# Four-stage graph network: GINE, attention, spline and PNA layers with layernorm

A Trainium2 kernel in Tile, and a series of changes to it. Each change is traced through the code, then its result is given.

The kernel sorts the edges twice on chip, by `dst` and by `src`, with one-hot matmuls that give each edge its place, and GpSimd scatters write the sorted records to `drec` and `srec`. Each message layer then walks `NB` blocks: GpSimd gathers node rows, TensorE flips them, and VectorE runs `tensor_tensor_scan` along four edge chunks, reset at segment starts by the `keep` mask. The node phases gather the last row of each segment, add the chunk ends and normalise into `x_sb`; the last stage gathers and merges the ends in each of five PNA layers and normalises once after them. Accesses to SBUF, PSUM and the DRAM tables are tracked, so readers wait for the writers they overlap, except inside groups declared free of dependence. The check's graph has 6250 nodes and 200704 padded edges, so `NT` is 52, `NG` 13, `NB` 98 and `C` 50176; an SBUF partition has about 208 KiB to use.

## The inputs

The reference program's inputs, by name, type and shape:

~~~text
x: float32 [6250, 32]
src: int32 [200000]
dst: int32 [200000]
edge_attr_16: float32 [200000, 16]
edge_attr_2: float32 [200000, 2]
edge_attr_32: float32 [200000, 32]
L0_gnn_eps: float32 [1]
L1_gnn_beta: float32 [1]
L2_gnn_weight: float32 [25, 32, 32]
L2_gnn_root_weight: float32 [32, 32]
L2_gnn_bias: float32 [32]
L3_gnn_edge_W: float32 [5, 16, 8]
L3_gnn_edge_b: float32 [5, 8]
L3_gnn_pre_W: float32 [5, 4, 24, 8]
L3_gnn_pre_b: float32 [5, 4, 8]
L3_gnn_post_W: float32 [5, 4, 32, 8]
L3_gnn_post_b: float32 [5, 4, 8]
L3_gnn_lin_W: float32 [5, 32, 32]
L3_gnn_lin_b: float32 [5, 32]
~~~

## The kernel

This version passes the check below.

~~~python
from contextlib import ExitStack
import concourse.bass as bass
import concourse.tile as tile
from concourse import mybir
from concourse._compat import with_exitstack
F32 = mybir.dt.float32
BF16 = mybir.dt.bfloat16
I32 = mybir.dt.int32
U8 = mybir.dt.uint8
AF = mybir.ActivationFunctionType
OP = mybir.AluOpType
AX = mybir.AxisListType
PSUM = bass.MemoryType.PSUM
P = 128
F = 32
T = 4
LAYERS = 5
K = 5
BLK = 2048
COL = 512
BIG = 1.5e38
DREC = F + 16 + 2
SREC = 4
W_PRE, W_POST, W_LIN, W_POB = 0, 256, 768, 896
W_COLS = 897
@with_exitstack
def kernel_body(
    ctx: ExitStack,
    tc: tile.TileContext,
    x: bass.AP,
    src: bass.AP,
    dst: bass.AP,
    ea16: bass.AP,
    ea2: bass.AP,
    ea32: bass.AP,
    eps: bass.AP,
    beta: bass.AP,
    l2_w: bass.AP,
    l2_root: bass.AP,
    l2_bias: bass.AP,
    l3_w: bass.AP,
    l3_ew: bass.AP,
    l3_pe: bass.AP,
    l3_eb: bass.AP,
    l3_rows: bass.AP,
    out: bass.AP,
):
    nc = tc.nc
    NP = x.shape[0]
    N = out.shape[0]
    NT = NP // P
    NG = NT // 4
    EP = src.shape[0]
    NB = EP // BLK
    C = EP // 4
    SUB = BLK // P
    HALF = SUB // 2
    assert NT % 4 == 0 and HALF * NT <= 512
    drec = tc.dram_tile([EP, DREC], F32, name="drec")
    srec = tc.dram_tile([EP, SREC], F32, name="srec")
    ea16t = tc.dram_tile([NB, 64, COL], F32, name="ea16t")
    xtab = tc.dram_tile([NP, F], F32, name="xtab")
    ntab = tc.dram_tile([NP, 2 * F], F32, name="ntab")
    keeps = {k: tc.dram_tile([EP + NP, 1], F32, name=f"keep_{k}") for k in "ds"}
    keeps_b = {k: tc.dram_tile([EP, 1], U8, name=f"keepb_{k}") for k in "ds"}
    tab_sum = tc.dram_tile([EP + 1, F], F32, name="tab_sum")
    tab_soft = tc.dram_tile([EP + 1, F + 2], F32, name="tab_soft")
    tab_pna = tc.dram_tile([EP + 1, 2 * F], F32, name="tab_pna")
    const = ctx.enter_context(tc.tile_pool(name="const", bufs=1))
    diff = const.tile([P, P], I32, name="diff")
    nc.gpsimd.iota(diff, pattern=[[1, P]], base=0, channel_multiplier=-1)
    ident = const.tile([P, P], F32, name="ident")
    nc.vector.tensor_scalar(ident, diff, 0.0, None, op0=OP.is_equal)
    before = const.tile([P, P], F32, name="before")
    nc.vector.tensor_scalar(before, diff, 0.0, None, op0=OP.is_gt)
    before_b = const.tile([P, P], BF16, name="before_b")
    nc.vector.tensor_copy(before_b, before)
    ones = const.tile([P, P], F32, name="ones")
    nc.vector.memset(ones, 1.0)
    ones_b = const.tile([P, 64], BF16, name="ones_b")
    nc.vector.memset(ones_b, 1.0)
    zero1 = const.tile([P, 1], F32, name="zero1")
    nc.vector.memset(zero1, 0.0)
    lane_i = const.tile([P, 1], I32, name="lane_i")
    nc.gpsimd.iota(lane_i, pattern=[[0, 1]], base=0, channel_multiplier=1)
    lane = const.tile([P, 1], F32, name="lane")
    nc.vector.tensor_copy(lane, lane_i)
    row_i = const.tile([P, P], I32, name="row_i")
    nc.gpsimd.iota(row_i, pattern=[[1, P]], base=0, channel_multiplier=0)
    grp_p = const.tile([P, 1], I32, name="grp_p")
    nc.vector.tensor_single_scalar(grp_p, lane_i, 5, op=OP.logical_shift_right)
    grp_c = const.tile([P, P], I32, name="grp_c")
    nc.vector.tensor_single_scalar(grp_c, row_i, 5, op=OP.logical_shift_right)
    grp_pf = const.tile([P, 1], F32, name="grp_pf")
    nc.vector.tensor_copy(grp_pf, grp_p)
    same32 = const.tile([P, P], F32, name="same32")
    nc.vector.tensor_scalar(same32, grp_c, grp_pf, None, op0=OP.is_equal)
    grp_h = const.tile([P, 1], I32, name="grp_h")
    nc.vector.tensor_single_scalar(grp_h, lane_i, 4, op=OP.logical_shift_right)
    grp_hf = const.tile([P, 1], F32, name="grp_hf")
    nc.vector.tensor_copy(grp_hf, grp_h)
    same16 = const.tile([64, P], F32, name="same16")
    nc.vector.tensor_scalar(same16, grp_c[:64], grp_hf[:64], None, op0=OP.is_equal)
    knots = const.tile([P, K + 2], F32, name="knots")
    for k in range(K):
        nc.vector.memset(knots[:, k:k + 1], -float(k))
    nc.vector.memset(knots[:, K:K + 1], 1.0)
    nc.vector.memset(knots[:, K + 1:K + 2], 1e-5 * 2.0 ** -20)
    one_c, eps_c = knots[:, K:K + 1], knots[:, K + 1:K + 2]
    node_f = const.tile([P, NT], F32, name="node_f")
    nc.gpsimd.iota(node_f, pattern=[[P, NT]], base=0, channel_multiplier=1,
                   allow_small_or_imprecise_dtypes=True)
    blank = const.tile([1, 2 * F], F32, name="blank")
    nc.vector.memset(blank, 0.0)
    blank_soft = const.tile([1, F + 2], F32, name="blank_soft")
    nc.vector.memset(blank_soft[:, :F + 1], 0.0)
    nc.vector.memset(blank_soft[:, F + 1:], -BIG)
    blank_pna = const.tile([1, 2 * F], F32, name="blank_pna")
    nc.vector.memset(blank_pna[:, :F], 0.0)
    nc.vector.memset(blank_pna[:, F:], -BIG)
    nc.sync.dma_start(tab_sum[EP:EP + 1, :], blank[:, :F])
    nc.sync.dma_start(tab_soft[EP:EP + 1, :], blank_soft)
    nc.sync.dma_start(tab_pna[EP:EP + 1, :], blank_pna)
    def spread(name, ap, n):
        t = const.tile([P, n], F32, name=name)
        nc.sync.dma_start(t, bass.AP(tensor=ap.tensor, offset=ap.offset, ap=[[0, P], [1, n]]))
        return t
    eps_t = spread("eps_t", eps, 1)
    beta_t = spread("beta_t", beta, 1)
    bias_t = spread("bias_t", l2_bias, F)
    x_sb = const.tile([P, NT, F], F32, name="x_sb")
    nc.sync.dma_start(x_sb, x.rearrange("(t p) f -> p t f", p=P))
    xtab_v = xtab.rearrange("(t p) f -> p t f", p=P)
    ntab_v = ntab.rearrange("(t p) f -> p t f", p=P)
    src_ix = const.tile([P, NB, 4, 4], I32, name="src_ix")
    def bc(ap, shape):
        return ap.to_broadcast(shape)
    def counting_sort(tag, key, other, words, table, fill):
        cnt = const.tile([P, NT], F32, name=f"cnt_{tag}")
        last = const.tile([P, NT], I32, name=f"last_{tag}")
        over = const.tile([P, 3, NT], F32, name=f"over_{tag}")
        nover = const.tile([P, 3, NT], F32, name=f"nover_{tag}")
        with ExitStack() as c2:
            hold = c2.enter_context(tc.tile_pool(name=f"sort_{tag}", bufs=1))
            work = c2.enter_context(tc.tile_pool(name=f"sortw_{tag}", bufs=2))
            key_i = hold.tile([P, NB, SUB], I32, name="key_i")
            other_i = hold.tile([P, NB, SUB], I32, name="other_i")
            for t, a in ((key_i, key), (other_i, other)):
                nc.sync.dma_start(t, a.rearrange("(b p i) -> p b i", p=P, i=SUB))
            lo_i = hold.tile([P, NB, SUB], I32, name="lo_i")
            nc.vector.tensor_single_scalar(lo_i, key_i, P - 1, op=OP.bitwise_and)
            hi_i = hold.tile([P, NB, SUB], I32, name="hi_i")
            nc.vector.tensor_single_scalar(hi_i, key_i, 7, op=OP.logical_shift_right)
            def one_hots(b):
                lo = work.tile([P, SUB, P], BF16, name="oh_lo")
                nc.vector.tensor_tensor(lo, bc(row_i[:, None, :], [P, SUB, P]),
                                        bc(lo_i[:, b, :, None], [P, SUB, P]), OP.is_equal)
                hi = work.tile([P, SUB, NT], BF16, name="oh_hi")
                nc.vector.tensor_tensor(hi, bc(row_i[:, None, :NT], [P, SUB, NT]),
                                        bc(hi_i[:, b, :, None], [P, SUB, NT]), OP.is_equal)
                return lo, hi
            begin = hold.tile([P, NT], F32, name="begin")
            with tc.tile_pool(name=f"hist_{tag}", bufs=1, space=PSUM) as ps:
                hist = ps.tile([P, NT], F32, name="hist")
                for b in range(NB):
                    lo, hi = one_hots(b)
                    for i in range(SUB):
                        nc.tensor.matmul(hist, lo[:, i, :], hi[:, i, :],
                                         start=(b == 0 and i == 0),
                                         stop=(b == NB - 1 and i == SUB - 1))
                nc.vector.tensor_copy(cnt, hist)
                below = ps.tile([P, NT], F32, name="below")
                nc.tensor.matmul(below, before, cnt, start=True, stop=True)
                total = ps.tile([P, NT], F32, name="total")
                nc.tensor.matmul(total, ones, cnt, start=True, stop=True)
                upto = hold.tile([P, NT], F32, name="upto")
                nc.vector.tensor_tensor_scan(upto, ones[:, :NT], total, initial=0.0,
                                             op0=OP.mult, op1=OP.add)
                nc.vector.tensor_sub(upto, upto, total)
                nc.vector.tensor_add(begin, upto, below)
            end = hold.tile([P, NT], F32, name="end")
            nc.vector.tensor_add(end, begin, cnt)
            has = hold.tile([P, NT], F32, name="has")
            nc.vector.tensor_single_scalar(has, cnt, 0.0, op=OP.is_gt)
            tmp = hold.tile([P, NT], F32, name="tmp")
            nc.vector.tensor_single_scalar(tmp, end, -1.0 - EP, op=OP.add)
            nc.vector.tensor_mul(tmp, tmp, has)
            nc.vector.tensor_single_scalar(last, tmp, float(EP), op=OP.add)
            for k in range(3):
                edge = float((k + 1) * C)
                nc.vector.tensor_single_scalar(tmp, begin, edge, op=OP.is_lt)
                nc.vector.scalar_tensor_tensor(over[:, k], end, edge, tmp, op0=OP.is_gt, op1=OP.mult)
            nc.vector.tensor_scalar(nover, over, BIG, -BIG, op0=OP.mult, op1=OP.add)
            first = hold.tile([P, NT], I32, name="first")
            spare = hold.tile([P, NT], F32, name="spare")
            nc.vector.tensor_single_scalar(spare, node_f, float(EP), op=OP.add)
            nc.vector.tensor_sub(tmp, begin, spare)
            nc.vector.tensor_mul(tmp, tmp, has)
            nc.vector.tensor_add(first, tmp, spare)
            keep = keeps[tag]
            fillt = hold.tile([P, (EP + NP) // P], F32, name="fillt")
            nc.vector.memset(fillt, 1.0)
            nc.sync.dma_start(keep.rearrange("(p e) o -> p (e o)", p=P), fillt)
            for t in range(NT):
                s = nc.gpsimd.indirect_dma_start(
                    out=keep, out_offset=bass.IndirectOffsetOnAxis(ap=first[:, t:t + 1], axis=0),
                    in_=zero1, in_offset=None)
                tc.declare_no_dep(s.ins, group=f"keep_{tag}", reason="each node has its own element")
                tc.add_to_no_dep_group(f"keep_{tag}", s.ins)
            psum = c2.enter_context(tc.tile_pool(name=f"sortp_{tag}", bufs=2, space=PSUM))
            prev = begin
            for b in range(NB):
                krow = work.tile([P, BLK], I32, name="krow")
                nc.sync.dma_start(krow, bass.AP(tensor=key.tensor, offset=key.offset + b * BLK,
                                                ap=[[0, P], [1, BLK]]))
                rec = fill(work, b, key_i, other_i)
                lo, hi = one_hots(b)
                same = work.tile([P, SUB, P], BF16, name="same")
                nc.vector.tensor_tensor(same, krow.rearrange("p (q i) -> p i q", i=SUB),
                                        bc(key_i[:, b, :, None], [P, SUB, P]), OP.is_equal)
                nc.vector.tensor_mul(same, same, bc(before_b[:, None, :], [P, SUB, P]))
                nc.vector.tensor_single_scalar(krow, krow, P - 1, op=OP.bitwise_and)
                lo_t = work.tile([P, BLK], F32, name="lo_t")
                nc.vector.tensor_scalar(lo_t, krow, lane, None, op0=OP.is_equal)
                ph = psum.tile([P, 2, 512], F32, name="ph")
                for i in range(SUB):
                    c0 = (i % HALF) * NT
                    nc.tensor.matmul(ph[:, i // HALF, c0:c0 + NT], lo[:, i, :], hi[:, i, :],
                                     start=True, stop=True)
                run = work.tile([P, SUB, NT], F32, name="run", bufs=3)
                pp = psum.tile([P, 2, 512], F32, name="pp")
                for i in range(SUB):
                    c0 = (i % HALF) * NT
                    o = pp[:, i // HALF, c0:c0 + NT]
                    nc.tensor.matmul(o, lo_t[:, i::SUB], prev, start=True, stop=False)
                    nc.tensor.matmul(o, same[:, i, :], ones_b[:, :NT], start=False, stop=True)
                    nc.vector.tensor_add(run[:, i], prev, ph[:, i // HALF, c0:c0 + NT])
                    prev = run[:, i]
                pick = work.tile([P, SUB, NT], F32, name="pick")
                nc.vector.tensor_mul(pick.rearrange("p (a i) h -> p a (i h)", a=2),
                                     pp[:, :, :HALF * NT],
                                     hi.rearrange("p (a i) h -> p a (i h)", a=2))
                place = work.tile([P, SUB], F32, name="place")
                nc.vector.tensor_reduce(place, pick, AX.X, OP.add)
                place_i = work.tile([P, SUB], I32, name="place_i")
                nc.vector.tensor_copy(place_i, place)
                for i in range(SUB):
                    s = nc.gpsimd.indirect_dma_start(
                        out=table,
                        out_offset=bass.IndirectOffsetOnAxis(ap=place_i[:, i:i + 1], axis=0),
                        in_=rec[:, i, :], in_offset=None)
                    tc.declare_no_dep(s.ins, group=f"rec_{tag}", reason="places are a permutation")
                    tc.add_to_no_dep_group(f"rec_{tag}", s.ins)
        return cnt, last, over, nover
    def block_rows(ap, b):
        return ap[b * BLK:(b + 1) * BLK, :].rearrange("(p i) w -> p i w", i=SUB)
    def fill_d(work, b, key_i, other_i):
        a32 = work.tile([P, SUB, F], F32, name="a32")
        nc.sync.dma_start(a32, block_rows(ea32, b))
        a16 = work.tile([P, SUB, 16], F32, name="a16")
        nc.sync.dma_start(a16, block_rows(ea16, b))
        rec = work.tile([P, SUB, DREC], F32, name="rec", bufs=3)
        nc.scalar.copy(rec[:, :, :F], a32)
        nc.scalar.copy(rec[:, :, F:F + 16], a16)
        ri = rec.bitcast(I32)
        nc.scalar.copy(ri[:, :, F + 16], other_i[:, b])
        nc.scalar.copy(ri[:, :, F + 17], key_i[:, b])
        return rec
    def fill_s(work, b, key_i, other_i):
        rec = work.tile([P, SUB, SREC], F32, name="rec", bufs=3)
        a2 = work.tile([P, SUB, 2], F32, name="a2")
        nc.sync.dma_start(a2, block_rows(ea2, b))
        nc.scalar.copy(rec[:, :, :2], a2)
        ri = rec.bitcast(I32)
        nc.scalar.copy(ri[:, :, 2], other_i[:, b])
        nc.scalar.copy(ri[:, :, 3], key_i[:, b])
        return rec
    cnt_d, last_d, over_d, nover_d = counting_sort("d", dst, src, DREC, drec, fill_d)
    cnt_s, last_s, over_s, nover_s = counting_sort("s", src, dst, SREC, srec, fill_s)
    tc.strict_bb_all_engine_barrier()
    with tc.tile_pool(name="keeps", bufs=2) as pool:
        for tag in "ds":
            kf = pool.tile([P, EP // P], F32, name="kf")
            nc.sync.dma_start(kf, keeps[tag][:EP].rearrange("(p e) o -> p (e o)", p=P))
            kb = pool.tile([P, EP // P], U8, name="kb")
            nc.vector.tensor_copy(kb, kf)
            nc.sync.dma_start(keeps_b[tag].rearrange("(p e) o -> p (e o)", p=P), kb)
    mpool = ctx.enter_context(tc.tile_pool(name="mask", bufs=1))
    def load_keep(tag):
        keep = mpool.tile([P, C], U8, name="keep")
        for c in range(4):
            ap = keeps_b[tag][c * C:(c + 1) * C, :]
            nc.sync.dma_start(keep[c * F:(c + 1) * F, :],
                              bass.AP(tensor=ap.tensor, offset=ap.offset, ap=[[0, F], [1, C]]))
        return keep
    def rows_of(tab, b, w):
        return bass.AP(tensor=tab.tensor, offset=tab.offset + b * COL * w,
                       ap=[[4 * w, P], [C * w, 4], [1, 4 * w]])
    def gather(t, table, index):
        for j in range(4):
            for c in range(4):
                nc.gpsimd.indirect_dma_start(
                    out=t[:, j, c, :], out_offset=None, in_=table,
                    in_offset=bass.IndirectOffsetOnAxis(ap=index(c, j), axis=0))
    def flip_in(ps, of):
        for j in range(4):
            nc.tensor.transpose(ps[:, j::4], of(j), ident)
    def flip_out(pool, t):
        po = pool.tile([P, 4, P], F32, name="po")
        for j in range(4):
            nc.tensor.transpose(po[:, j, :], t[:, j::4], ident)
        return po.rearrange("p j (c f) -> p c j f", c=4)
    def resets(pool, keep, b):
        r = pool.tile([P, COL], F32, name="reset")
        nc.scalar.activation(r, keep[:, b * COL:(b + 1) * COL], AF.Copy, scale=BIG, bias=-BIG)
        return r
    def store_sum(work, ptr, tab, b, total):
        o = work.tile([P, 4, 4, F], F32, name="o")
        nc.scalar.copy(o, flip_out(ptr, total))
        nc.sync.dma_start(rows_of(tab, b, F), o.rearrange("p c j f -> p c (j f)"))
    def gather_last(t, tab, last):
        for i in range(NT):
            nc.gpsimd.indirect_dma_start(
                out=t[:, i, :], out_offset=None, in_=tab,
                in_offset=bass.IndirectOffsetOnAxis(ap=last[:, i:i + 1], axis=0))
    def chunk_ends(pool, tab, w):
        t = pool.tile([P, 3, w], F32, name="ends")
        nc.sync.dma_start(t, bass.AP(tensor=tab.tensor, offset=tab.offset + (C - 1) * w,
                                     ap=[[0, P], [C * w, 3], [1, w]]))
        return t
    def add_ends(pool, acc, over, ends):
        for k in range(3):
            t = pool.tile([P, NT, F], F32, name="t_end")
            nc.vector.tensor_mul(t, bc(over[:, k, :, None], [P, NT, F]),
                                 bc(ends[:, k, None, :], [P, NT, F]))
            nc.vector.tensor_add(acc, acc, t)
    def node_sums(pool, tab, last, over):
        s = pool.tile([P, NT, F], F32, name="sums")
        gather_last(s, tab, last)
        add_ends(pool, s, over, chunk_ends(pool, tab, F))
        return s
    def layernorm(pool, y):
        m = pool.tile([P, NT], F32, name="ln_m")
        nc.vector.tensor_reduce(m, y, AX.X, OP.add)
        nc.vector.tensor_single_scalar(m, m, 1.0 / F, op=OP.mult)
        nc.vector.tensor_sub(y, y, bc(m[:, :, None], [P, NT, F]))
        sq = pool.tile([P, NT, F], F32, name="ln_sq")
        nc.vector.tensor_mul(sq, y, y)
        v = pool.tile([P, NT], F32, name="ln_v")
        nc.vector.tensor_reduce(v, sq, AX.X, OP.add)
        nc.scalar.activation(v, v, AF.Sqrt, scale=2.0 ** -20 / F, bias=eps_c)
        nc.vector.tensor_single_scalar(v, v, 2.0 ** 10, op=OP.mult)
        nc.vector.reciprocal(v, v)
        nc.vector.tensor_mul(x_sb, y, bc(v[:, :, None], [P, NT, F]))
    def node_flip(pool, psum, t, name):
        r = pool.tile([P, NG * P], F32, name=name)
        for g0 in range(0, NG, 4):
            n = min(4, NG - g0)
            ps = psum.tile([P, 512], F32, name="pn")
            for g in range(n):
                a = 4 * (g0 + g)
                nc.tensor.transpose(ps[:, g * P:(g + 1) * P],
                                    t[:, a:a + 4, :].rearrange("p t f -> p (t f)"), ident)
            nc.scalar.copy(r[:, g0 * P:(g0 + n) * P], ps[:, :n * P])
        return r
    nc.sync.dma_start(xtab_v, x_sb)
    keep = load_keep("d")
    with ExitStack() as c2:
        dpool = c2.enter_context(tc.tile_pool(name="dix", bufs=1))
        dst_ix = dpool.tile([P, NB, 4, 4], I32, name="dst_ix")
        with ExitStack() as c3:
            work = c3.enter_context(tc.tile_pool(name="l0", bufs=3))
            pin = c3.enter_context(tc.tile_pool(name="l0_in", bufs=2, space=PSUM))
            pout = c3.enter_context(tc.tile_pool(name="l0_out", bufs=2, space=PSUM))
            prev = None
            for b in range(NB):
                rec = work.tile([P, 4, 4, DREC], F32, name="rec")
                nc.sync.dma_start(rec.rearrange("p c j w -> p c (j w)"), rows_of(drec, b, DREC))
                ri = rec.bitcast(I32)
                nc.vector.tensor_copy(src_ix[:, b], ri[:, :, :, F + 16])
                nc.vector.tensor_copy(dst_ix[:, b], ri[:, :, :, F + 17])
                g = work.tile([P, 4, 4, F], F32, name="g")
                gather(g, xtab, lambda c, j, b=b: src_ix[:, b, c, j:j + 1])
                m = work.tile([P, 4, 4, F], F32, name="m")
                nc.vector.tensor_add(m, g, rec[:, :, :, :F].rearrange("p c j w -> p j c w"))
                a16 = work.tile([P, 4, 4, 16], F32, name="a16")
                nc.scalar.copy(a16, rec[:, :, :, F:F + 16].rearrange("p c j w -> p j c w"))
                pa = pin.tile([64, COL], F32, name="pa")
                flip_in(pa, lambda j: a16[:, j].rearrange("p c f -> p (c f)"))
                at = work.tile([64, COL], F32, name="at")
                nc.vector.tensor_copy(at, pa)
                nc.sync.dma_start(ea16t[b], at)
                pm = pin.tile([P, COL], F32, name="pm")
                flip_in(pm, lambda j: m[:, j].rearrange("p c f -> p (c f)"))
                mt = work.tile([P, COL], F32, name="mt")
                nc.scalar.activation(mt, pm, AF.Relu)
                s = work.tile([P, COL], F32, name="s")
                nc.vector.tensor_tensor_scan(
                    s, keep[:, b * COL:(b + 1) * COL], mt,
                    initial=0.0 if prev is None else prev[:, COL - 1:COL], op0=OP.mult, op1=OP.add)
                prev = s
                store_sum(work, pout, tab_sum, b, s)
        with tc.tile_pool(name="n0", bufs=1) as pool:
            y = node_sums(pool, tab_sum, last_d, over_d)
            t = pool.tile([P, NT, F], F32, name="t")
            scale = pool.tile([P, 1], F32, name="scale")
            nc.vector.tensor_single_scalar(scale, eps_t, 1.0, op=OP.add)
            nc.vector.scalar_tensor_tensor(t, x_sb, scale, y, op0=OP.mult, op1=OP.add)
            nc.vector.tensor_add(y, t, x_sb)
            layernorm(pool, y)
            sq = pool.tile([P, NT, F], F32, name="sq")
            nc.vector.tensor_mul(sq, x_sb, x_sb)
            n2 = pool.tile([P, NT], F32, name="n2")
            nc.vector.tensor_reduce(n2, sq, AX.X, OP.add)
            nc.vector.tensor_single_scalar(n2, n2, 1e-24, op=OP.max)
            nc.scalar.activation(n2, n2, AF.Sqrt)
            nc.vector.reciprocal(n2, n2)
            both = pool.tile([P, NT, 2 * F], F32, name="both")
            nc.vector.tensor_mul(both[:, :, :F], x_sb, bc(n2[:, :, None], [P, NT, F]))
            nc.vector.tensor_copy(both[:, :, F:], x_sb)
            nc.sync.dma_start(ntab_v, both)
            nc.sync.dma_start(xtab_v, both[:, :, :F])
        with ExitStack() as c3:
            work = c3.enter_context(tc.tile_pool(name="l1", bufs=2))
            pin = c3.enter_context(tc.tile_pool(name="l1_in", bufs=4, space=PSUM))
            pout = c3.enter_context(tc.tile_pool(name="l1_out", bufs=3, space=PSUM))
            prev = None
            for b in range(NB):
                gs = work.tile([P, 4, 4, 2 * F], F32, name="gs", bufs=3)
                gather(gs, ntab, lambda c, j, b=b: src_ix[:, b, c, j:j + 1])
                gd = work.tile([P, 4, 4, F], F32, name="gd", bufs=3)
                gather(gd, xtab, lambda c, j, b=b: dst_ix[:, b, c, j:j + 1])
                nc.vector.tensor_mul(gd, gd, gs[:, :, :, :F])
                pc = pin.tile([P, COL], F32, name="pin")
                flip_in(pc, lambda j: gd[:, j].rearrange("p c f -> p (c f)"))
                ct = work.tile([P, COL], F32, name="ct")
                nc.scalar.copy(ct, pc)
                pe = pin.tile([P, COL], F32, name="pin")
                nc.tensor.matmul(pe, same32, ct, start=True, stop=True)
                gx = work.tile([P, 4, 4, F], F32, name="gx")
                nc.scalar.copy(gx, gs[:, :, :, F:])
                px = pin.tile([P, COL], F32, name="pin")
                flip_in(px, lambda j: gx[:, j].rearrange("p c f -> p (c f)"))
                e = work.tile([P, COL], F32, name="e")
                nc.vector.tensor_scalar(e, pe, beta_t, None, op0=OP.mult)
                r = resets(work, keep, b)
                mx = work.tile([P, COL + 1], F32, name="mx", bufs=3)
                if prev is None:
                    nc.vector.memset(mx[:, :1], -BIG)
                else:
                    nc.vector.tensor_copy(mx[:, :1], prev[0][:, COL:])
                nc.vector.tensor_tensor_scan(
                    mx[:, 1:], r, e, initial=-BIG if prev is None else prev[0][:, COL:],
                    op0=OP.add, op1=OP.max)
                d = work.tile([P, COL], F32, name="d")
                nc.vector.tensor_add(d, mx[:, :COL], r)
                nc.vector.tensor_sub(d, d, mx[:, 1:])
                nc.scalar.activation(d, d, AF.Exp)
                nc.vector.tensor_sub(e, e, mx[:, 1:])
                nc.scalar.activation(e, e, AF.Exp)
                w = work.tile([P, COL], F32, name="w")
                nc.vector.tensor_mul(w, e, px)
                num = work.tile([P, COL], F32, name="num", bufs=3)
                nc.vector.tensor_tensor_scan(
                    num, d, w, initial=0.0 if prev is None else prev[1][:, COL - 1:],
                    op0=OP.mult, op1=OP.add)
                den = work.tile([P, COL], F32, name="den", bufs=3)
                nc.vector.tensor_tensor_scan(
                    den, d, e, initial=0.0 if prev is None else prev[2][:, COL - 1:],
                    op0=OP.mult, op1=OP.add)
                prev = (mx, num, den)
                o = work.tile([P, 4, 4, F + 2], F32, name="o")
                nc.scalar.copy(o[:, :, :, :F], flip_out(pout, num))
                nc.scalar.copy(o[:, :, :, F:F + 1], flip_out(pout, den)[:, :, :, :1])
                nc.scalar.copy(o[:, :, :, F + 1:], flip_out(pout, mx[:, 1:])[:, :, :, :1])
                nc.sync.dma_start(rows_of(tab_soft, b, F + 2), o.rearrange("p c j f -> p c (j f)"))
    with tc.tile_pool(name="n1", bufs=1) as pool:
        s = pool.tile([P, NT, F + 2], F32, name="soft")
        gather_last(s, tab_soft, last_d)
        ends = chunk_ends(pool, tab_soft, F + 2)
        num = pool.tile([P, NT, F], F32, name="num")
        den = pool.tile([P, NT], F32, name="den")
        top = pool.tile([P, NT], F32, name="top")
        nc.vector.tensor_copy(top, s[:, :, F + 1])
        mx = pool.tile([P, 3, NT], F32, name="mx")
        for k in range(3):
            nc.vector.tensor_scalar(mx[:, k], nover_d[:, k], ends[:, k, F + 1:], None, op0=OP.add)
            nc.vector.tensor_max(top, top, mx[:, k])
        w = pool.tile([P, NT], F32, name="w")
        nc.vector.tensor_sub(w, s[:, :, F + 1], top)
        nc.scalar.activation(w, w, AF.Exp)
        nc.vector.tensor_mul(num, s[:, :, :F], bc(w[:, :, None], [P, NT, F]))
        nc.vector.tensor_mul(den, s[:, :, F], w)
        t = pool.tile([P, NT, F], F32, name="t")
        for k in range(3):
            nc.vector.tensor_sub(w, mx[:, k], top)
            nc.scalar.activation(w, w, AF.Exp)
            nc.vector.tensor_mul(w, w, over_d[:, k])
            nc.vector.tensor_mul(t, bc(w[:, :, None], [P, NT, F]),
                                 bc(ends[:, k, None, :F], [P, NT, F]))
            nc.vector.tensor_add(num, num, t)
            nc.vector.scalar_tensor_tensor(den, w, ends[:, k, F:F + 1], den, op0=OP.mult, op1=OP.add)
        nc.vector.tensor_single_scalar(den, den, 1e-30, op=OP.max)
        nc.vector.reciprocal(den, den)
        nc.vector.tensor_mul(num, num, bc(den[:, :, None], [P, NT, F]))
        nc.vector.tensor_add(num, num, x_sb)
        layernorm(pool, num)
        nc.sync.dma_start(xtab_v, x_sb)
    keep = load_keep("s")
    with ExitStack() as c2:
        wpool = c2.enter_context(tc.tile_pool(name="l2w", bufs=1))
        wk = wpool.tile([P, K * K, P], F32, name="wk")
        nc.sync.dma_start(wk, l2_w)
        root = wpool.tile([P, P], F32, name="root")
        nc.sync.dma_start(root, l2_root)
        with ExitStack() as c3:
            work = c3.enter_context(tc.tile_pool(name="l2", bufs=2))
            pin = c3.enter_context(tc.tile_pool(name="l2_in", bufs=3, space=PSUM))
            pmm = c3.enter_context(tc.tile_pool(name="l2_mm", bufs=3, space=PSUM))
            pout = c3.enter_context(tc.tile_pool(name="l2_out", bufs=2, space=PSUM))
            prev = None
            for b in range(NB):
                rec = work.tile([P, 4, 4, SREC], F32, name="rec", bufs=3)
                nc.sync.dma_start(rec.rearrange("p c j w -> p c (j w)"), rows_of(srec, b, SREC))
                ix = work.tile([P, 4, 4], I32, name="ix", bufs=3)
                nc.vector.tensor_copy(ix, rec.bitcast(I32)[:, :, :, 2])
                g = work.tile([P, 4, 4, F], F32, name="g", bufs=3)
                gather(g, xtab, lambda c, j: ix[:, c, j:j + 1])
                uv = work.tile([P, 4, 4, 2], F32, name="uv")
                nc.vector.tensor_scalar(uv, rec[:, :, :, :2], 0.0, 1.0, op0=OP.max, op1=OP.min)
                hats = []
                for a in range(2):
                    wide = work.tile([P, 4, 4, F], F32, name="wide")
                    nc.vector.tensor_copy(wide, bc(uv[:, :, :, a, None].rearrange("p c j o -> p j c o"),
                                                   [P, 4, 4, F]))
                    pu = pin.tile([P, COL], F32, name="pin")
                    flip_in(pu, lambda j: wide[:, j].rearrange("p c f -> p (c f)"))
                    h = work.tile([P, K, COL], F32, name=f"hat{a}")
                    for k in range(K):
                        nc.scalar.activation(h[:, k], pu, AF.Abs, scale=float(K - 1),
                                             bias=knots[:, k:k + 1])
                    nc.scalar.activation(h, h, AF.Relu, scale=-1.0, bias=one_c)
                    hats.append(h)
                px = pin.tile([P, COL], F32, name="pin")
                flip_in(px, lambda j: g[:, j].rearrange("p c f -> p (c f)"))
                u = hats[0]
                for k in range(K):
                    nc.vector.tensor_mul(u[:, k], u[:, k], px)
                msg = work.tile([P, COL], F32, name="msg")
                for k1 in range(K):
                    pk = pmm.tile([P, COL], F32, name="pk")
                    for k0 in range(K):
                        nc.tensor.matmul(pk, wk[:, k1 * K + k0, :], u[:, k0],
                                         start=(k0 == 0), stop=(k0 == K - 1))
                    if k1 == 0:
                        nc.vector.tensor_mul(msg, hats[1][:, 0], pk)
                    else:
                        z = work.tile([P, COL], F32, name="z")
                        nc.vector.tensor_mul(z, hats[1][:, k1], pk)
                        nc.vector.tensor_add(msg, msg, z)
                s = work.tile([P, COL], F32, name="s", bufs=3)
                nc.vector.tensor_tensor_scan(
                    s, keep[:, b * COL:(b + 1) * COL], msg,
                    initial=0.0 if prev is None else prev[:, COL - 1:], op0=OP.mult, op1=OP.add)
                prev = s
                store_sum(work, pout, tab_sum, b, s)
        with tc.tile_pool(name="n2", bufs=1) as pool, \
                tc.tile_pool(name="n2p", bufs=2, space=PSUM) as psum:
            y = node_sums(pool, tab_sum, last_s, over_s)
            deg = pool.tile([P, NT], F32, name="deg")
            nc.vector.tensor_single_scalar(deg, cnt_s, 1.0, op=OP.max)
            nc.vector.reciprocal(deg, deg)
            nc.vector.tensor_mul(y, y, bc(deg[:, :, None], [P, NT, F]))
            xt = node_flip(pool, psum, x_sb, "xt")
            for g0 in range(0, NG, 4):
                n = min(4, NG - g0)
                ps = psum.tile([P, 512], F32, name="pr")
                for g in range(n):
                    nc.tensor.matmul(ps[:, g * P:(g + 1) * P],
                                     xt[:, (g0 + g) * P:(g0 + g + 1) * P], root,
                                     start=True, stop=True)
                yv = y[:, 4 * g0:4 * (g0 + n), :].rearrange("p t f -> p (t f)")
                nc.vector.tensor_add(yv, yv, ps[:, :n * P])
            nc.vector.tensor_add(y, y, bc(bias_t[:, None, :], [P, NT, F]))
            nc.vector.tensor_add(y, y, x_sb)
            layernorm(pool, y)
    keep = load_keep("d")
    with ExitStack() as c2:
        wpool = c2.enter_context(tc.tile_pool(name="l3w", bufs=1))
        npool = c2.enter_context(tc.tile_pool(name="n3", bufs=1))
        wl = wpool.tile([P, LAYERS, W_COLS], F32, name="wl")
        nc.sync.dma_start(wl, l3_w)
        ew = wpool.tile([8, LAYERS, 64], F32, name="ew")
        nc.sync.dma_start(ew, l3_ew)
        pew = wpool.tile([8, LAYERS, P], F32, name="pew")
        nc.sync.dma_start(pew, l3_pe)
        ebt = wpool.tile([8, LAYERS, P], F32, name="ebt")
        nc.sync.dma_start(ebt, l3_eb)
        rows = wpool.tile([P, LAYERS, 2 * F], F32, name="rows")
        nc.sync.dma_start(rows, bass.AP(tensor=l3_rows.tensor, offset=l3_rows.offset,
                                        ap=[[0, P], [1, LAYERS * 2 * F]]).rearrange(
            "p (l w) -> p l w", l=LAYERS))
        has = wpool.tile([P, NT], F32, name="has")
        nc.vector.tensor_single_scalar(has, cnt_d, 0.0, op=OP.is_gt)
        rcnt = wpool.tile([P, NT], F32, name="rcnt")
        nc.vector.tensor_single_scalar(rcnt, cnt_d, 1.0, op=OP.max)
        nc.vector.reciprocal(rcnt, rcnt)
        xl = x_sb
        for layer in range(LAYERS):
            w = wl[:, layer]
            a_sb = npool.tile([P, NT, F], F32, name="a_sb")
            wc = npool.tile([64, P], F32, name="wc")
            xt = None
            with tc.tile_pool(name=f"n3a_{layer}", bufs=1) as pool, \
                    tc.tile_pool(name=f"n3ap_{layer}", bufs=2, space=PSUM) as psum:
                pw = psum.tile([64, P], F32, name="pw", bufs=1)
                nc.tensor.matmul(pw, ew[:, layer], pew[:, layer], start=True, stop=True)
                nc.vector.tensor_mul(wc, pw, same16)
                pb = psum.tile([P, F], F32, name="pb", bufs=1)
                nc.tensor.matmul(pb, ebt[:, layer], pew[:, layer, :F], start=True, stop=True)
                brow = pool.tile([P, F], F32, name="brow")
                nc.vector.tensor_add(brow, pb, rows[:, layer, :F])
                xt = node_flip(npool, psum, xl, "xt")
                b_sb = pool.tile([P, NT, F], F32, name="b_sb")
                for g0 in range(0, NG, 2):
                    n = min(2, NG - g0)
                    ps = psum.tile([P, 2, 256], F32, name="pab")
                    for g in range(n):
                        nc.tensor.matmul(ps[:, g, :], xt[:, (g0 + g) * P:(g0 + g + 1) * P],
                                         w[:, W_PRE:W_PRE + 256], start=True, stop=True)
                    t0, t1 = 4 * g0, 4 * (g0 + n)
                    nc.scalar.copy(
                        b_sb[:, t0:t1].rearrange("p (g t) f -> p g (t f)", g=n), ps[:, :n, P:])
                    nc.vector.tensor_add(
                        a_sb[:, t0:t1].rearrange("p (g t) f -> p g t f", g=n),
                        ps[:, :n, :P].rearrange("p g (t f) -> p g t f", f=F),
                        bc(brow[:, None, None, :], [P, n, 4, F]))
                nc.sync.dma_start(xtab_v, b_sb)
            with ExitStack() as c3:
                work = c3.enter_context(tc.tile_pool(name=f"l3_{layer}", bufs=3))
                pin = c3.enter_context(tc.tile_pool(name=f"l3_in_{layer}", bufs=3, space=PSUM))
                pout = c3.enter_context(tc.tile_pool(name=f"l3_out_{layer}", bufs=4, space=PSUM))
                prev = None
                for b in range(NB):
                    at = work.tile([64, COL], F32, name="at")
                    nc.sync.dma_start(at, ea16t[b])
                    g = work.tile([P, 4, 4, F], F32, name="g")
                    gather(g, xtab, lambda c, j, b=b: src_ix[:, b, c, j:j + 1])
                    pm = pin.tile([P, COL], F32, name="pm")
                    nc.tensor.matmul(pm, wc, at, start=True, stop=False)
                    for j in range(4):
                        nc.tensor.matmul(pm[:, j::4], g[:, j].rearrange("p c f -> p (c f)"), ident,
                                         start=False, stop=(j == 3))
                    r = resets(work, keep, b)
                    s = work.tile([P, COL], F32, name="s")
                    nc.vector.tensor_tensor_scan(
                        s, keep[:, b * COL:(b + 1) * COL], pm,
                        initial=0.0 if prev is None else prev[0][:, COL - 1:],
                        op0=OP.mult, op1=OP.add)
                    mx = work.tile([P, COL], F32, name="mx")
                    nc.vector.tensor_tensor_scan(
                        mx, r, pm, initial=-BIG if prev is None else prev[1][:, COL - 1:],
                        op0=OP.add, op1=OP.max)
                    prev = (s, mx)
                    o = work.tile([P, 4, 4, 2 * F], F32, name="o")
                    nc.scalar.copy(o[:, :, :, :F], flip_out(pout, s))
                    nc.vector.tensor_copy(o[:, :, :, F:], flip_out(pout, mx))
                    nc.sync.dma_start(rows_of(tab_pna, b, 2 * F), o.rearrange("p c j f -> p c (j f)"))
            with tc.tile_pool(name=f"n3b_{layer}", bufs=1) as pool, \
                    tc.tile_pool(name=f"n3bp_{layer}", bufs=2, space=PSUM) as psum:
                raw = pool.tile([P, NT, 2 * F], F32, name="raw")
                gather_last(raw, tab_pna, last_d)
                ends = chunk_ends(pool, tab_pna, 2 * F)
                add_ends(pool, raw[:, :, :F], over_d, ends[:, :, :F])
                top = raw[:, :, F:]
                for k in range(3):
                    t = pool.tile([P, NT, F], F32, name="t_end")
                    nc.vector.tensor_add(t, bc(nover_d[:, k, :, None], [P, NT, F]),
                                         bc(ends[:, k, None, F:], [P, NT, F]))
                    nc.vector.tensor_max(top, top, t)
                ssum = pool.tile([P, NT, F], F32, name="ssum")
                nc.vector.tensor_mul(ssum, a_sb, bc(cnt_d[:, :, None], [P, NT, F]))
                nc.vector.tensor_add(ssum, ssum, raw[:, :, :F])
                mean = pool.tile([P, NT, F], F32, name="mean")
                nc.vector.tensor_mul(mean, ssum, bc(rcnt[:, :, None], [P, NT, F]))
                high = pool.tile([P, NT, F], F32, name="high")
                nc.vector.tensor_add(high, top, a_sb)
                nc.vector.tensor_mul(high, high, bc(has[:, :, None], [P, NT, F]))
                parts = [xt, node_flip(pool, psum, mean, "mean_t"),
                         node_flip(pool, psum, ssum, "ssum_t"), node_flip(pool, psum, high, "high_t")]
                post = pool.tile([P, NG * P], F32, name="post")
                xn = npool.tile([P, NT, F], F32, name=f"xl{(layer + 1) % 2}")
                for g0 in range(0, NG, 4):
                    n = min(4, NG - g0)
                    cols = slice(g0 * P, (g0 + n) * P)
                    ps = psum.tile([P, 512], F32, name="pp")
                    for k, part in enumerate(parts):
                        nc.tensor.matmul(ps[:, :n * P], w[:, W_POST + k * P:W_POST + (k + 1) * P],
                                         part[:, cols], start=(k == 0), stop=(k == 3))
                    nc.scalar.activation(post[:, cols], ps[:, :n * P], AF.Identity,
                                         bias=w[:, W_POB:W_POB + 1])
                    pl = psum.tile([P, 512], F32, name="pl")
                    for g in range(n):
                        nc.tensor.matmul(pl[:, g * P:(g + 1) * P],
                                         post[:, (g0 + g) * P:(g0 + g + 1) * P],
                                         w[:, W_LIN:W_LIN + P], start=True, stop=True)
                    nc.vector.tensor_add(xn[:, 4 * g0:4 * (g0 + n), :],
                                         pl[:, :n * P].rearrange("p (t f) -> p t f", f=F),
                                         bc(rows[:, layer, None, F:], [P, 4 * n, F]))
                nc.vector.tensor_single_scalar(xn, xn, 0.0, op=OP.max)
                xl = xn
        with tc.tile_pool(name="end", bufs=1) as pool:
            y = pool.tile([P, NT, F], F32, name="y")
            nc.vector.tensor_add(y, x_sb, xl)
            layernorm(pool, y)
    full = N // P
    nc.sync.dma_start(out[:full * P].rearrange("(t p) f -> p t f", p=P), x_sb[:, :full, :])
    if N % P:
        nc.sync.dma_start(out[full * P:], x_sb[:N % P, full, :])
def kernel(x, src, dst, edge_attr_16, edge_attr_2, edge_attr_32, L0_gnn_eps, L1_gnn_beta,
           L2_gnn_weight, L2_gnn_root_weight, L2_gnn_bias, L3_gnn_edge_W, L3_gnn_edge_b,
           L3_gnn_pre_W, L3_gnn_pre_b, L3_gnn_post_W, L3_gnn_post_b, L3_gnn_lin_W, L3_gnn_lin_b):
    import numpy as np
    import concourse.bacc as bacc
    from concourse.bass_utils import run_bass_kernel_spmd
    x, src, dst = np.asarray(x), np.asarray(src), np.asarray(dst)
    n, e = x.shape[0], src.shape[0]
    n_pad = (n // 512 + 1) * 512
    e_pad = -(-e // BLK) * BLK
    ft = F // T
    def padded(a, rows, value=0):
        a = np.asarray(a)
        p = np.full((rows, *a.shape[1:]), value, a.dtype)
        p[:a.shape[0]] = a
        return p
    def diagonal(w, times):
        w = np.asarray(w)
        k, m = w.shape[-2:]
        d = np.zeros((*w.shape[:-2], times * k, times * m), w.dtype)
        for i in range(times):
            d[..., i * k:(i + 1) * k, i * m:(i + 1) * m] = w
        return d
    def towers(w):
        w = np.asarray(w)
        d = np.zeros((LAYERS, F, F), w.dtype)
        for t in range(T):
            d[:, t * ft:(t + 1) * ft, t * ft:(t + 1) * ft] = w[:, t]
        return d
    pre, post = np.asarray(L3_gnn_pre_W), np.asarray(L3_gnn_post_W)
    parts = [diagonal(towers(pre[:, :, k * ft:(k + 1) * ft]), 4) for k in range(2)]
    parts += [diagonal(towers(post[:, :, k * ft:(k + 1) * ft]), 4) for k in range(4)]
    parts += [diagonal(L3_gnn_lin_W, 4)]
    pob = np.asarray(L3_gnn_post_b).reshape(LAYERS, F)
    parts += [np.tile(pob, (1, 4))[:, :, None]]
    l3_w = np.ascontiguousarray(np.concatenate(parts, axis=2).transpose(1, 0, 2))
    e_w = np.asarray(L3_gnn_edge_W).transpose(2, 0, 1)
    l3_ew = np.ascontiguousarray(np.tile(e_w, (1, 1, 4)))
    p_e = pre[:, :, 2 * ft:].transpose(2, 0, 1, 3).reshape(ft, LAYERS, F)
    l3_pe = np.ascontiguousarray(np.tile(p_e, (1, 1, 4)))
    l3_eb = np.ascontiguousarray(
        np.broadcast_to(np.asarray(L3_gnn_edge_b).T[:, :, None], (ft, LAYERS, P)))
    l3_rows = np.ascontiguousarray(np.concatenate(
        [np.asarray(L3_gnn_pre_b).reshape(LAYERS, F), np.asarray(L3_gnn_lin_b)], axis=1))
    arrays = {
        "x": padded(x, n_pad),
        "src": padded(src, e_pad, n_pad - 1),
        "dst": padded(dst, e_pad, n_pad - 1),
        "ea16": padded(edge_attr_16, e_pad),
        "ea2": padded(edge_attr_2, e_pad),
        "ea32": padded(edge_attr_32, e_pad),
        "eps": np.asarray(L0_gnn_eps),
        "beta": np.asarray(L1_gnn_beta),
        "l2_w": np.ascontiguousarray(diagonal(L2_gnn_weight, 4).transpose(1, 0, 2)),
        "l2_root": diagonal(L2_gnn_root_weight, 4),
        "l2_bias": np.asarray(L2_gnn_bias),
        "l3_w": l3_w, "l3_ew": l3_ew, "l3_pe": l3_pe, "l3_eb": l3_eb, "l3_rows": l3_rows,
    }
    nc = bacc.Bacc("TRN2", target_bir_lowering=False, num_devices=1)
    args = [nc.dram_tensor(f"in_{k}_dram", a.shape, mybir.dt.from_np(a.dtype), kind="ExternalInput").ap()
            for k, a in arrays.items()]
    args.append(nc.dram_tensor("out_0_dram", (n, F), F32, kind="ExternalOutput").ap())
    with tile.TileContext(nc) as tc:
        kernel_body(tc, *args)
    r = run_bass_kernel_spmd(nc, [{f"in_{k}_dram": a for k, a in arrays.items()}], core_ids=[0])
    return r.results[0]["out_0_dram"]
~~~

## The check

Each version is built for the chip and then run in the instruction-level simulator with its race detector on. The run must end, and the outputs must be finite and agree with the reference within bounds. A version can fail by a data race (a PSUM bank conflict among them), a semaphore race, a deadlock, NaN or inf, wrong values, a read of memory that it has not written, or a refusal by the build. The simulator fills memory that was never written with NaN and refuses most reads of bytes that still belong to an earlier tile. Tile gives a tile its slot at its first write; tiles of one tag take their slots in the order in which the code first writes them, while other ready work may be reordered; a deadlock over slots is found when the kernel is built.

## Change 1, to the kernel above

~~~diff
--- before.py
+++ after.py
@@ -207,6 +207,11 @@
                     in_=zero1, in_offset=None)
                 tc.declare_no_dep(s.ins, group=f"keep_{tag}", reason="each node has its own element")
                 tc.add_to_no_dep_group(f"keep_{tag}", s.ins)
+            kf = hold.tile([P, EP // P], F32, name="kf")
+            nc.sync.dma_start(kf, keep[:EP].rearrange("(p e) o -> p (e o)", p=P))
+            kb = hold.tile([P, EP // P], U8, name="kb")
+            nc.vector.tensor_copy(kb, kf)
+            nc.sync.dma_start(keeps_b[tag].rearrange("(p e) o -> p (e o)", p=P), kb)
             psum = c2.enter_context(tc.tile_pool(name=f"sortp_{tag}", bufs=2, space=PSUM))
             prev = begin
             for b in range(NB):
@@ -277,14 +282,6 @@
         return rec
     cnt_d, last_d, over_d, nover_d = counting_sort("d", dst, src, DREC, drec, fill_d)
     cnt_s, last_s, over_s, nover_s = counting_sort("s", src, dst, SREC, srec, fill_s)
-    tc.strict_bb_all_engine_barrier()
-    with tc.tile_pool(name="keeps", bufs=2) as pool:
-        for tag in "ds":
-            kf = pool.tile([P, EP // P], F32, name="kf")
-            nc.sync.dma_start(kf, keeps[tag][:EP].rearrange("(p e) o -> p (e o)", p=P))
-            kb = pool.tile([P, EP // P], U8, name="kb")
-            nc.vector.tensor_copy(kb, kf)
-            nc.sync.dma_start(keeps_b[tag].rearrange("(p e) o -> p (e o)", p=P), kb)
     mpool = ctx.enter_context(tc.tile_pool(name="mask", bufs=1))
     def load_keep(tag):
         keep = mpool.tile([P, C], U8, name="keep")
~~~

The change moves the conversion of `keep` into the U8 table `keeps_b` into `counting_sort`, and removes the all-engine barrier after the two sorts. Two things are to be checked: whether the load of `kf` waits for every scatter of the group `keep_{tag}`, and whether the reads of `drec` and `srec` through `rows_of` wait for every scatter of the group `rec_{tag}`.

The loop `for t in range(NT)` issues 52 scatters with `out=keep`, after the store of `fillt`. `declare_no_dep` and `add_to_no_dep_group` free members of `keep_{tag}` only from one another. The load `nc.sync.dma_start(kf, keep[:EP].rearrange("(p e) o -> p (e o)", p=P))` is no member, and it overlaps all 53 writes of a tracked `tc.dram_tile`. It therefore waits for the completion of each, and `kb`, its store and `load_keep` follow by read-after-write. `kf` and `kb` add 6272 + 1568 bytes to sort pools of 118144; with 21784 in `const` that is 147768 of about 212,800.

Each of `drec` and `srec` receives 98 x 16 = 1568 scatters with `out=table`. `rows_of` builds its pattern with `tensor=tab.tensor`, so a load of `rec` names the same tracked tensor and lies outside `rec_{tag}`. Since `out=table` covers the whole table, every block's load overlaps every scatter and waits for all 1568 completions. The removed barrier ordered no pair of accesses that these waits leave open.

Verdict: it passes the check.

Result: the version passed the check.

## Change 2, on top of change 1

~~~diff
--- before.py
+++ after.py
@@ -209,7 +209,7 @@
                 tc.add_to_no_dep_group(f"keep_{tag}", s.ins)
             kf = hold.tile([P, EP // P], F32, name="kf")
             nc.sync.dma_start(kf, keep[:EP].rearrange("(p e) o -> p (e o)", p=P))
-            kb = hold.tile([P, EP // P], U8, name="kb")
+            kb = hold.tile([P, EP // P], BF16, name="kb")
             nc.vector.tensor_copy(kb, kf)
             nc.sync.dma_start(keeps_b[tag].rearrange("(p e) o -> p (e o)", p=P), kb)
             psum = c2.enter_context(tc.tile_pool(name=f"sortp_{tag}", bufs=2, space=PSUM))
@@ -284,7 +284,7 @@
     cnt_s, last_s, over_s, nover_s = counting_sort("s", src, dst, SREC, srec, fill_s)
     mpool = ctx.enter_context(tc.tile_pool(name="mask", bufs=1))
     def load_keep(tag):
-        keep = mpool.tile([P, C], U8, name="keep")
+        keep = mpool.tile([P, C], BF16, name="keep")
         for c in range(4):
             ap = keeps_b[tag][c * C:(c + 1) * C, :]
             nc.sync.dma_start(keep[c * F:(c + 1) * F, :],
~~~

The change makes the SBUF tiles `kb` and `keep` BF16 and leaves the declaration of the DRAM table `keeps_b` as it was. Two things are to be checked: whether the wider `keep` in `mpool` fits in SBUF beside the pools open with it, and whether each `nc.sync.dma_start` between `keeps_b` and `kb` or `keep` has a source and destination dtype that its queue accepts.

`mpool` is opened on `ctx`, so `keep` stays beside every later pool. In BF16 it takes 50176 x 2 = 100352 bytes per partition. During a `n3b_{layer}` phase `l3w` holds 26036 bytes, `n3` 27136 and the phase's own pool 67328, which is 120500 together. The sum, 220852, exceeds the limit of about 212,800 before `const` is counted. That is a fault, but the pools opened on `ctx`, `const` and `mpool` among them, are closed only after every call has been traced.

`keeps_b` is still U8. In `counting_sort("d", dst, src, DREC, drec, fill_d)` the vector copy fills `kb` as BF16, and `nc.sync.dma_start(keeps_b[tag].rearrange("(p e) o -> p (e o)", p=P), kb)` then moves a 2-byte float to a 1-byte integer. The Trainium skill's page "DMA: Bandwidth & Descriptors" calls such a transfer a cast and allows it from GpSimd alone, enforced at build time. This call comes first, before `load_keep`, whose loads from U8 into BF16 cast the other way. The build stops at this store.

Verdict: the build refuses it.

Result: the version was refused by the build.

~~~text
ValueError: only gpsimd can initiate dmas that cast (dtypes that differ, or float32r to float32r), but attempted to cast in_=AP(tensor=Tile(name='kb_2311', shape=VecI64([128, 1568]), dtype=dt.bfloat16, base_partition=0, manual_sbuf_range=None, manual_base_name=None, donated_from=None), offset=0, ap=[[1568, 128], [1, 1568]], const_val=None, runtime_checks=(), dep_tracking_offset=None) to out=AP(tensor=Tile(name='keepb_d_64', shape=VecI64([200704, 1]), dtype=dt.uint8, base_partition=0, manual_sbuf_range=None, manual_base_name=None, donated_from=None), offset=0, ap=[[1568, 128], [1, 1568]], const_val=None, runtime_checks=(), dep_tracking_offset=None)
  line 780, in kernel: kernel_body(tc, *args)
  line 283, in kernel_body: cnt_d, last_d, over_d, nover_d = counting_sort("d", dst, src, DREC, drec, fill_d)
[cut]
~~~

## Change 3, on top of change 1

~~~diff
--- before.py
+++ after.py
@@ -540,9 +540,9 @@
                     hats.append(h)
                 px = pin.tile([P, COL], F32, name="pin")
                 flip_in(px, lambda j: g[:, j].rearrange("p c f -> p (c f)"))
-                u = hats[0]
+                u = work.tile([P, K, COL], F32, name="u")
                 for k in range(K):
-                    nc.vector.tensor_mul(u[:, k], u[:, k], px)
+                    nc.vector.tensor_mul(u[:, k], hats[0][:, k], px)
                 msg = work.tile([P, COL], F32, name="msg")
                 for k1 in range(K):
                     pk = pmm.tile([P, COL], F32, name="pk")
@@ -602,7 +602,8 @@
         rcnt = wpool.tile([P, NT], F32, name="rcnt")
         nc.vector.tensor_single_scalar(rcnt, cnt_d, 1.0, op=OP.max)
         nc.vector.reciprocal(rcnt, rcnt)
-        xl = x_sb
+        xl = npool.tile([P, NT, F], F32, name="xl0")
+        nc.vector.tensor_copy(xl, x_sb)
         for layer in range(LAYERS):
             w = wl[:, layer]
             a_sb = npool.tile([P, NT, F], F32, name="a_sb")
~~~

The change writes the products with `px` to a new tile `u` instead of over `hats[0]`, and starts the layer loop from a copy of `x_sb` named `xl0`. Two things are to be checked: whether the `l2` pool with `u` fits in SBUF beside the other open pools, and whether the first `xl0` tile is released before a later `xn` takes its slot.

`u` is `[P, K, COL]` in F32, 5 x 512 x 4 = 10240 bytes, and `work` has `bufs=2`, so it adds 20480. The other tags of `l2` come to 70848, of which `hat0` and `hat1` are 40960; `l2w` holds 13312. With `keep` at 50176 and `const` at 21784 the phase needs 176600 bytes of about 212,800, so both buffers fit. Each product reads `hats[0][:, k]` and `px` as before, and the 25 matmuls per block read `u`, so the values are unchanged.

The first `xl0` is written by `nc.vector.tensor_copy(xl, x_sb)` and read only by the 13 transposes of `node_flip(npool, psum, xl, "xt")` in layer 0. Layer 0 writes `xn` under `xl1`. The next write under `xl0` is layer 1's `xn`; it depends on layer 1's `xt`, flipped from `xl1`, which is itself computed from layer 0's `xt`. Those transposes thus precede it, the one slot is free by then, and no wait leads back to itself.

Verdict: it passes the check.

Result: the version passed the check.

## Change 4, to the kernel above

~~~diff
--- before.py
+++ after.py
@@ -543,9 +543,9 @@
                     hats.append(h)
                 px = pin.tile([P, COL], F32, name="pin")
                 flip_in(px, lambda j: g[:, j].rearrange("p c f -> p (c f)"))
-                u = hats[0]
+                u = work.tile([P, K, COL], F32, name="u")
                 for k in range(K):
-                    nc.vector.tensor_mul(u[:, k], u[:, k], px)
+                    nc.vector.tensor_mul(u[:, k], hats[0][:, k], px)
                 msg = work.tile([P, COL], F32, name="msg")
                 for k1 in range(K):
                     pk = pmm.tile([P, COL], F32, name="pk")
@@ -605,7 +605,8 @@
         rcnt = wpool.tile([P, NT], F32, name="rcnt")
         nc.vector.tensor_single_scalar(rcnt, cnt_d, 1.0, op=OP.max)
         nc.vector.reciprocal(rcnt, rcnt)
-        xl = x_sb
+        xl = npool.tile([P, NT, F], F32, name="xl0")
+        nc.vector.tensor_copy(xl, x_sb)
         for layer in range(LAYERS):
             w = wl[:, layer]
             a_sb = npool.tile([P, NT, F], F32, name="a_sb")
~~~

The change gives the products with `px` their own tile `u` in `work`, and copies `x_sb` into an `npool` tile `xl0` that the first layer reads. Two things are to be checked: whether the last read of the first `xl0` precedes the write of the `xn` that shares its tag, and whether SBUF holds both buffers of `u` beside everything else live in that phase.

`npool` has `bufs=1`, and the tag `xl0` is written three times: by `nc.vector.tensor_copy(xl, x_sb)`, then as `xn` in layers 1 and 3. Layers 0, 2 and 4 write `xl1`. The copy has one set of readers, the 13 transposes in layer 0's `node_flip`, whose results pass to `xt`. Layer 0's `xn` needs `xt` as `parts[0]`, and layer 1's `xn` needs layer 0's `xn`. The copy's last read therefore lies upstream of the write that reuses its slot. `x_sb` itself is unchanged until the final `layernorm`, so the closing sum still reads the right rows.

The tag `xl0` already existed, so `npool` does not grow. `u` adds 2 x 10240 = 20480 bytes to the 70848 of `l2`, beside 13312 in `l2w`, 50176 for `keep` and 21784 in `const`: 176600 of about 212,800. The slot of a new `u` is freed by the 25 matmuls of two blocks earlier, which need nothing from the new block. The product is the same, with one PSUM operand, `px`.

Verdict: it passes the check.

Result: the version passed the check.

## Change 5, to the kernel above

~~~diff
--- before.py
+++ after.py
@@ -105,7 +105,7 @@
     for k in range(K):
         nc.vector.memset(knots[:, k:k + 1], -float(k))
     nc.vector.memset(knots[:, K:K + 1], 1.0)
-    nc.vector.memset(knots[:, K + 1:K + 2], 1e-5 * 2.0 ** -20)
+    nc.vector.memset(knots[:, K + 1:K + 2], 1e-5)
     one_c, eps_c = knots[:, K:K + 1], knots[:, K + 1:K + 2]
     node_f = const.tile([P, NT], F32, name="node_f")
     nc.gpsimd.iota(node_f, pattern=[[P, NT]], base=0, channel_multiplier=1,
~~~

The change sets the constant column `eps_c` of `knots` to 1e-5 in place of 1e-5 times 2.0 ** -20. Two things are to be checked: whether the `AF.Sqrt` in `layernorm`, with its scale, `eps_c` and the multiplication by 2.0 ** 10, yields the square root of variance plus 1e-5, and whether the other columns of `knots`, `one_c` included, keep the values that their readers need.

`layernorm` reduces the squares of 32 features into `v`, then runs `nc.scalar.activation(v, v, AF.Sqrt, scale=2.0 ** -20 / F, bias=eps_c)` and multiplies by 2.0 ** 10. The variance thus enters the root scaled by 2.0 ** -20, while `eps_c` enters at 1e-5. Multiplying by 2.0 ** 10 gives the root of variance + 1e-5 x 2.0 ** 20, which is variance + 10.486, where variance + 1e-5 is wanted.

The size of the loss can be bounded in `n1`. There `num` divided by `den` is a weighted mean of rows of `x_sb` whose mean square is at most 1, and `x_sb` is added, so the variance is at most 4. The result is then at most the root of 4 / 14.486, about 0.53, where a normalised row has 1.

The columns `-float(k)` and `one_c` are written by other memsets, so the hats stay right; only `layernorm` reads `eps_c`. All four calls divide their rows by too large a root, and the last writes the `x_sb` that is stored to `out`.

Verdict: it gives wrong values.

Result: the version gave wrong values.

~~~text
output 0 (6250, 32): relative error 1.552e-01 (under 2e-2 is asked for); farthest at (5345, 5): 4.218908786773682 for 1.8131651878356934
~~~

## Change 6, to the kernel above

~~~diff
--- before.py
+++ after.py
@@ -62,7 +62,7 @@
     xtab = tc.dram_tile([NP, F], F32, name="xtab")
     ntab = tc.dram_tile([NP, 2 * F], F32, name="ntab")
     keeps = {k: tc.dram_tile([EP + NP, 1], F32, name=f"keep_{k}") for k in "ds"}
-    keeps_b = {k: tc.dram_tile([EP, 1], U8, name=f"keepb_{k}") for k in "ds"}
+    keeps_b = {k: tc.dram_tile([EP, 1], BF16, name=f"keepb_{k}") for k in "ds"}
     tab_sum = tc.dram_tile([EP + 1, F], F32, name="tab_sum")
     tab_soft = tc.dram_tile([EP + 1, F + 2], F32, name="tab_soft")
     tab_pna = tc.dram_tile([EP + 1, 2 * F], F32, name="tab_pna")
~~~

The change declares the DRAM tables `keeps_b` as BF16 and leaves the SBUF tiles `kb` and `keep` as they were. Two things are to be checked: whether the hand-built `bass.AP` in `load_keep` addresses the elements that the store of `kb` wrote, and whether the `nc.sync.dma_start` calls that write and read `keeps_b` have source and destination dtypes that their queue accepts.

The store of `kb` writes element p x 1568 + e of `keeps_b[tag]` from partition p. `load_keep` slices from `c * C` and builds `ap=[[0, F], [1, C]]` on `ap.tensor` with `ap.offset`, and both count elements. Chunk c therefore reads elements c x 50176 to c x 50176 + 50175, repeated over 32 partitions, whatever the element's width. The addressing agrees with the store.

`kb` is declared U8 in the pool `keeps`, and `nc.vector.tensor_copy(kb, kf)` fills it with 0 or 1. The next line, `nc.sync.dma_start(keeps_b[tag].rearrange("(p e) o -> p (e o)", p=P), kb)`, now has a uint8 source and a bfloat16 destination. By the Trainium skill's page "DMA: Bandwidth & Descriptors", a transfer between differing dtypes is a cast, which only a DMA issued from GpSimd may do, and this is enforced when the kernel is built. A DMA issued from `nc.sync` has its descriptors generated in hardware, not by GpSimd.

The loads in `load_keep`, from BF16 into the U8 tile `keep`, have the same fault. They are traced after the loop over `"ds"`, so its first pass, the store for `d`, is where the build stops.

Verdict: the build refuses it.

Result: the version was refused by the build.

~~~text
ValueError: only gpsimd can initiate dmas that cast (dtypes that differ, or float32r to float32r), but attempted to cast in_=AP(tensor=Tile(name='kb_32038', shape=VecI64([128, 1568]), dtype=dt.uint8, base_partition=0, manual_sbuf_range=None, manual_base_name=None, donated_from=None), offset=0, ap=[[1568, 128], [1, 1568]], const_val=None, runtime_checks=(), dep_tracking_offset=None) to out=AP(tensor=Tile(name='keepb_d_64', shape=VecI64([200704, 1]), dtype=dt.bfloat16, base_partition=0, manual_sbuf_range=None, manual_base_name=None, donated_from=None), offset=0, ap=[[1568, 128], [1, 1568]], const_val=None, runtime_checks=(), dep_tracking_offset=None)
  line 783, in kernel: kernel_body(tc, *args)
  line 287, in kernel_body: nc.sync.dma_start(keeps_b[tag].rearrange("(p e) o -> p (e o)", p=P), kb)
~~~

## Change 7, to the kernel above

~~~diff
--- before.py
+++ after.py
@@ -105,7 +105,7 @@
     for k in range(K):
         nc.vector.memset(knots[:, k:k + 1], -float(k))
     nc.vector.memset(knots[:, K:K + 1], 1.0)
-    nc.vector.memset(knots[:, K + 1:K + 2], 1e-5 * 2.0 ** -20)
+    nc.vector.memset(knots[:, K + 1:K + 2], 1e-5)
     one_c, eps_c = knots[:, K:K + 1], knots[:, K + 1:K + 2]
     node_f = const.tile([P, NT], F32, name="node_f")
     nc.gpsimd.iota(node_f, pattern=[[P, NT]], base=0, channel_multiplier=1,
@@ -348,8 +348,7 @@
         nc.vector.tensor_mul(sq, y, y)
         v = pool.tile([P, NT], F32, name="ln_v")
         nc.vector.tensor_reduce(v, sq, AX.X, OP.add)
-        nc.scalar.activation(v, v, AF.Sqrt, scale=2.0 ** -20 / F, bias=eps_c)
-        nc.vector.tensor_single_scalar(v, v, 2.0 ** 10, op=OP.mult)
+        nc.scalar.activation(v, v, AF.Sqrt, scale=1.0 / F, bias=eps_c)
         nc.vector.reciprocal(v, v)
         nc.vector.tensor_mul(x_sb, y, bc(v[:, :, None], [P, NT, F]))
     def node_flip(pool, psum, t, name):
~~~

The change sets `eps_c` to 1e-5, gives the `AF.Sqrt` in `layernorm` a scale of 1.0 / F, and drops the multiplication by 2.0 ** 10. Two things are to be checked: whether the new scale and bias yield the same standard deviation for `nc.vector.reciprocal`, and whether `AF.Sqrt` is accurate enough over the range of arguments it now receives.

`v` holds the sum of 32 squares. The old call formed 2.0 ** -20 x (v / 32 + 1e-5), took the root and multiplied by 2.0 ** 10. The new one forms v x 1.0 / F + 1e-5 and takes the root. The old scale and bias are the new ones times an exact power of two, so both give the square root of variance + 1e-5 to `nc.vector.reciprocal`. Only `layernorm` reads `eps_c`, so its value and its one use change together.

The new argument is 2.0 ** 20 times the old one. It is never below 1e-5, so the reciprocal stays finite, and v / 32 cannot overflow where the fp32 `v` did not. The Trainium skill's page "ScalarE: Activation LUTs" says the tables cover a function's natural fp32 domain; it gives the square root a measured 58 ULP in [1, 2), about 7e-6 relative, and a generation budget of 65536 ULP, at most 2.0 ** -7. Even that budget is 0.8 percent of a row's scale, and the measured error is about a thousandth of it. The same function already runs unscaled on `n2`, so the larger arguments bring no new kind of evaluation.

Verdict: it passes the check.

Result: the version passed the check.
